# Layer-0 attention phase: softmax reciprocal and layer-norm root moved to ScalarE Ln/Exp, with VectorE, ScalarE and TensorE steps reordered

A Trainium2 kernel in raw Bass, reviewed for correctness before it was run.

## The reference

~~~python
import numpy as np
import jax
import jax.numpy as jnp
def _softmax(x, axis=-1):
    return jax.nn.softmax(x, axis=axis)
def _gelu(x):
    return jax.nn.gelu(x, approximate=True)
def _silu(x):
    return jax.nn.silu(x)
def _sigmoid(x):
    return jax.nn.sigmoid(x)
def _layernorm(x, axis=-1, eps=1e-05):
    m = jnp.mean(x, axis=axis, keepdims=True)
    v = jnp.var(x, axis=axis, keepdims=True)
    return (x - m) / jnp.sqrt(v + eps)
def _scatter_add(tgt, idx, src, axis=0):
    return tgt.at[idx].add(src)
def _segment_sum(src, seg, n):
    return jax.ops.segment_sum(src, seg, n)
kernel_name = 'mk_gnn_preln_d2_gnn_r32_10fe89'
def setup_inputs(seed: int=0):
    np.random.seed(seed)
    _w = jnp.asarray
    def _rec_inputs():
        import jax
        import jax.numpy as jnp
        _gk = jax.random.key(seed)
        x = -0.000202 + 1 * jax.random.normal(jax.random.fold_in(_gk, 1), (50000, 128), jnp.float32)
        src = jax.random.randint(jax.random.fold_in(_gk, 2), (50000,), 0, 50000, jnp.int32)
        dst = jax.random.randint(jax.random.fold_in(_gk, 3), (50000,), 0, 50000, jnp.int32)
        _o = jnp.argsort(dst, stable=True)
        src = src[_o]
        dst = dst[_o]
        edge_attr_64 = 0.000135552 + 1.00015 * jax.random.normal(jax.random.fold_in(_gk, 12), (50000, 64), jnp.float32)
        return (x, src, dst, edge_attr_64)
    x, src, dst, edge_attr_64 = _rec_inputs()
    def _L0_gnn_setup():
        import jax, jax.numpy as jnp
        import numpy as np
        import math
        N, D_IN, H, C = (50000, 128, 4, 32)
        E = 25000
        key = jax.random.key(seed)
        ks = jax.random.split(key, 12)
        s = 0.05
        inp = {'x': jax.random.normal(ks[0], (N, D_IN), dtype=jnp.float32), 'edge_index': jax.random.randint(ks[1], (2, E), 0, N, dtype=jnp.int32), 'Wq': jax.random.normal(ks[2], (D_IN, H * C), dtype=jnp.float32) * s, 'bq': jax.random.normal(ks[3], (H * C,), dtype=jnp.float32) * s, 'Wk': jax.random.normal(ks[4], (D_IN, H * C), dtype=jnp.float32) * s, 'bk': jax.random.normal(ks[5], (H * C,), dtype=jnp.float32) * s, 'Wv': jax.random.normal(ks[6], (D_IN, H * C), dtype=jnp.float32) * s, 'bv': jax.random.normal(ks[7], (H * C,), dtype=jnp.float32) * s, 'Wskip': jax.random.normal(ks[8], (D_IN, H * C), dtype=jnp.float32) * s, 'bskip': jax.random.normal(ks[9], (H * C,), dtype=jnp.float32) * s}
        return inp
    _L0_gnn_all = _L0_gnn_setup()
    _L0_gnn_in = {k: v for k, v in _L0_gnn_all.items() if k in ('Wq', 'bq', 'Wk', 'bk', 'Wv', 'bv', 'Wskip', 'bskip')}
    del _L0_gnn_all
    def _L1_gnn_setup():
        import jax, jax.numpy as jnp
        import numpy as np
        N_NODES = 50000
        N_EDGES = 25000
        D_FEAT = 128
        D_EDGE = 64
        EMBED = 128
        key = jax.random.key(seed)
        ks = jax.random.split(key, 6)
        node_features = jax.random.normal(ks[0], (N_NODES, D_FEAT), dtype=jnp.float32)
        senders = jax.random.randint(ks[1], (N_EDGES,), 0, N_NODES)
        receivers = jax.random.randint(ks[2], (N_EDGES,), 0, N_NODES)
        edge_features = jax.random.normal(ks[3], (N_EDGES, D_EDGE), dtype=jnp.float32)
        W_kernel = jax.random.normal(ks[4], (D_FEAT, 2 * EMBED), dtype=jnp.float32) * (2.0 / (D_FEAT + 2 * EMBED)) ** 0.5
        W_bias = jnp.zeros((2 * EMBED,), dtype=jnp.float32)
        We_kernel = jax.random.normal(ks[5], (D_EDGE, EMBED), dtype=jnp.float32) * (2.0 / (D_EDGE + EMBED)) ** 0.5
        We_bias = jnp.zeros((EMBED,), dtype=jnp.float32)
        return dict(node_features=node_features, senders=senders, receivers=receivers, edge_features=edge_features, W_kernel=W_kernel, W_bias=W_bias, We_kernel=We_kernel, We_bias=We_bias)
    _L1_gnn_all = _L1_gnn_setup()
    _L1_gnn_in = {k: v for k, v in _L1_gnn_all.items() if k in ('W_kernel', 'W_bias', 'We_kernel', 'We_bias')}
    del _L1_gnn_all
    return {'x': x, 'src': src, 'dst': dst, 'edge_attr_64': edge_attr_64, 'L0_gnn_Wq': _L0_gnn_in['Wq'], 'L0_gnn_bq': _L0_gnn_in['bq'], 'L0_gnn_Wk': _L0_gnn_in['Wk'], 'L0_gnn_bk': _L0_gnn_in['bk'], 'L0_gnn_Wv': _L0_gnn_in['Wv'], 'L0_gnn_bv': _L0_gnn_in['bv'], 'L0_gnn_Wskip': _L0_gnn_in['Wskip'], 'L0_gnn_bskip': _L0_gnn_in['bskip'], 'L1_gnn_W_kernel': _L1_gnn_in['W_kernel'], 'L1_gnn_W_bias': _L1_gnn_in['W_bias'], 'L1_gnn_We_kernel': _L1_gnn_in['We_kernel'], 'L1_gnn_We_bias': _L1_gnn_in['We_bias']}
def reference(x, src, dst, edge_attr_64, L0_gnn_Wq, L0_gnn_bq, L0_gnn_Wk, L0_gnn_bk, L0_gnn_Wv, L0_gnn_bv, L0_gnn_Wskip, L0_gnn_bskip, L1_gnn_W_kernel, L1_gnn_W_bias, L1_gnn_We_kernel, L1_gnn_We_bias):
    import jax
    import jax.numpy as jnp
    def _L0_gnn_ref(x, edge_index, Wq, bq, Wk, bk, Wv, bv, Wskip, bskip):
        import jax, jax.numpy as jnp
        import numpy as np
        import math
        N, D_IN, H, C = (50000, 128, 4, 32)
        E = 25000
        n = x.shape[0]
        q = (x @ Wq + bq).reshape(n, H, C)
        k = (x @ Wk + bk).reshape(n, H, C)
        v = (x @ Wv + bv).reshape(n, H, C)
        src, dst = (edge_index[0], edge_index[1])
        alpha = jnp.einsum('ehc,ehc->eh', q[dst], k[src]) / math.sqrt(C)
        amax = jax.ops.segment_max(alpha, dst, num_segments=n)
        ea = jnp.exp(alpha - amax[dst])
        denom = jax.ops.segment_sum(ea, dst, num_segments=n)
        alpha = ea / (denom[dst] + 1e-16)
        out = jax.ops.segment_sum(v[src] * alpha[:, :, None], dst, num_segments=n)
        out = out.reshape(n, H * C)
        out = out + (x @ Wskip + bskip)
        return out
    def _L1_gnn_ref(node_features, senders, receivers, edge_features, W_kernel, W_bias, We_kernel, We_bias):
        import jax, jax.numpy as jnp
        import numpy as np
        N_NODES = 50000
        N_EDGES = 25000
        D_FEAT = 128
        D_EDGE = 64
        EMBED = 128
        num_nodes = node_features.shape[-2]
        hW = node_features @ W_kernel + W_bias
        h_self, h = jnp.split(hW, 2, axis=-1)
        send_edges = h[senders]
        send_edges = send_edges + (edge_features @ We_kernel + We_bias)
        in_degree = jax.ops.segment_sum(jnp.ones_like(receivers), receivers, num_nodes).astype(jnp.float32)
        recv_degree = in_degree[receivers]
        send_edges = send_edges * jnp.clip(recv_degree, 1, None)[..., None]
        nodes = h_self + jax.ops.segment_sum(send_edges, receivers, num_nodes)
        return nodes
    edge_index = jnp.stack([src, dst])
    h = jnp.maximum(_layernorm(x, axis=-1), 0.0)
    x = x + _L0_gnn_ref(h, edge_index, L0_gnn_Wq, L0_gnn_bq, L0_gnn_Wk, L0_gnn_bk, L0_gnn_Wv, L0_gnn_bv, L0_gnn_Wskip, L0_gnn_bskip)
    h = jnp.maximum(_layernorm(x, axis=-1), 0.0)
    x = x + _L1_gnn_ref(h, src, dst, edge_attr_64, L1_gnn_W_kernel, L1_gnn_W_bias, L1_gnn_We_kernel, L1_gnn_We_bias)
    return x
_drawn_inputs = setup_inputs
def setup_inputs(seed=0):
    import zlib
    import numpy as np
    out = dict(_drawn_inputs(seed))
    spreads = {'L1_gnn_W_bias': (0.0, 0.1), 'L1_gnn_We_bias': (0.0, 0.1)}
    factors = {'L0_gnn_Wq': 8.0, 'L0_gnn_bq': 29.984, 'L0_gnn_Wk': 8.0, 'L0_gnn_bk': 64.0}
    for name, (base, spread) in spreads.items():
        noise = np.random.default_rng([zlib.crc32(name.encode()), seed]).standard_normal(out[name].shape)
        drawn = base * np.exp(spread * noise) if base else spread * noise
        out[name] = jnp.asarray(drawn.astype(out[name].dtype))
    for name, factor in factors.items():
        out[name] = (out[name] * factor).astype(out[name].dtype)
    return out
~~~

## The kernel before

This version passed the check below.

Parts that the change does not touch are left out, as marked.

~~~python
from contextlib import ExitStack
import numpy as np
import concourse.bass as bass
from concourse import mybir
from concourse.alu_op_type import AluOpType as ALU
F32 = mybir.dt.float32
BF16 = mybir.dt.bfloat16
I32 = mybir.dt.int32
ACT = mybir.ActivationFunctionType
AX_X = mybir.AxisListType.X
N, D, E, HEADS, DE = 50000, 128, 50000, 4, 64
CH = D // HEADS
NODES = 100
TILES = N // NODES
WIN = 128
B = 10
BATCHES = TILES // B
BH = B * HEADS
GROUP = B * NODES
STAT_SPANS = ((0, 12), (12, 25), (25, 37), (37, BATCHES))
HALF_UP = 12582912.0
EPS = 1e-5
BIG = 3.0e38
SCALE = 1.0 / float(np.sqrt(CH))
ROWS = 125
EROWS = E // ROWS
TG = TILES // ROWS
XW = D + 2
PB = 40
X_SLOTS = 6
KV_SLOTS = 3
PAIRS = PB // 2
LATE = 12
SEG = 2 * (WIN + 1)
EW = DE + 1
RSQRT_BITS = float(0x5F3759DF)
NEWTON = 3
STAT_STEPS = 4 + 3 * NEWTON + 1
EARLY = 2
POOL_STEPS = 6
NEVER = 2.0 * TILES
PARTS = (slice(0, 112), slice(112, ROWS))
LAST_PARTS = (slice(0, 96), slice(96, NODES))
FOURS = ((0, 4), (4, 8), (8, 10))
HALVES = ((0, 5), (5, 10))
N_ITEM = 8
ITEM = {"h0": 1, "h1": 2, "q0": 3, "q1": 4, "m0": 5, "q2": 6, "m1": 7, "m2": 8}
N_SOFT = 8
T_DVE = (STAT_STEPS + 8 + 1 + STAT_STEPS, 5)
T_ACT = (3, 2)
T_PE = (2, 2)
C_DVE = (STAT_STEPS + 16, 3)
C_ACT = (4, 2)
C_PE = (5, 2)
# ... lines 55 to 57 left out
def table_used(n):
    return 5 * (n // 3) + (2, 4, 5)[n % 3] if n >= 0 else 0
def by_act(n):
    return n % 5 == 4 and n // 5 >= LATE
def copied_by_act(n):
    return max(0, (n + 1) // 5 - LATE)
def copied_by_dve(n):
    return n + 1 - copied_by_act(n)
def table_stats_ready(eng, P, b):
    if b // 2 < EARLY:
        eng.wait_ge(P.stat, STAT_STEPS * min(b + 1, 3))
    else:
        eng.wait_ge(P.pool_stat, POOL_STEPS * (b // 2 + 1 - EARLY))
def real(k):
    return 0 <= k < BATCHES
class Turn:
    def __init__(self, eng, i, period, rates):
        self.period = period
        self.base = {per: eng.snap(i * (per * period)) for per in rates}
class Step:
    def __init__(self, k, turn=None):
        self.k, self.turn = k, turn
    def plus(self, n):
        return Step(self.k + n, self.turn)
    def real(self):
        return self.turn is not None or real(self.k)
    def count(self, per, n=0):
# ... lines 85 to 89 left out
def build(nc, x, edges, ea, Wq, bq, Wk, bk, Wv, bv, Ws, bs, W1, b1, We, be, out):
    x1 = nc.dram_tensor("x1_rows", (N, XW), F32, kind="Internal").ap()
    kv_rows = nc.dram_tensor("kv_rows", (N, 2 * D), F32, kind="Internal").ap()
    stat_rows = nc.dram_tensor("stat_rows", (N, 2), F32, kind="Internal").ap()
    seg_rows = nc.dram_tensor("seg_rows", (TILES, SEG), F32, kind="Internal").ap()
    edge_rows = nc.dram_tensor("edge_rows", (E, 2), I32, kind="Internal").ap()
    starts_dram = nc.dram_tensor("window_starts", (2 * TG, ROWS), I32, kind="Internal").ap()
    with ExitStack() as ctx:
        def sb(name, shape, dt=F32):
            return ctx.enter_context(nc.sbuf_tensor("sb_" + name, shape, dt))
        def bank(name):
            return ctx.enter_context(nc.psum_tensor("ps_" + name, [128, 512], F32))
        def sem(name):
            return ctx.enter_context(nc.semaphore(name))
# ... lines 104 to 136 left out
        hn = hn_raw[0:NODES, :].rearrange("n (t c) -> n t c", t=B)
        alpha = sb("alpha", [128, BH])
        segk = sb("segk", [BH, 2, SEG])
        fmax = sb("fmax", [BH, WIN])
        smax = sb("smax", [BH, WIN])
        dl = sb("dl", [BH, WIN])
        er = sb("er", [BH, WIN])
        fsum = sb("fsum", [BH, WIN])
        tot = sb("tot", [BH, WIN])
        tot_e = sb("tot_e", [BH, WIN])
        rtot = sb("rtot", [BH, WIN])
        wr = sb("wr", [BH, WIN])
        st = sb("st", [128, 2, 2 * B, 6])
        ssum = sb("ssum", [128, 2 * B])
        sdif = sb("sdif", [128, 2 * B])
        svar = sb("svar", [128, 2 * B])
        sd2 = sb("sd2", [128, 2 * B])
        sv2 = sb("sv2", [128, 2 * B])
        var = sb("var", [128, 2 * B])
        guess = sb("guess", [128, 2, 2 * B], I32)
        nwt = sb("nwt", [128, 2, 2 * B])
        nstat = sb("nstat", [NODES, TILES, 2])
        pstat = sb("pstat", [ROWS, PB * B, 2])
        pool_st = sb("pool_st", [ROWS, 6, 2 * B])
        minus_half = sb("minus_half", [ROWS, 2 * B])
        src_all = sb("src_all", [128, TILES], I32)
        drel_all = sb("drel_all", [128, TILES])
        wdeg_all = sb("wdeg_all", [128, TILES])
        xp_low = kv_raw[0:ROWS, 0:4 * B * D].rearrange("p (s t c) -> p s t c", s=4, t=B)
        xp_high = hT_raw[0:ROWS, 0:2 * B * D].rearrange("p (s t c) -> p s t c", s=2, t=B)
        kvp_low = kv_raw[0:ROWS, 4 * B * D:].rearrange("p (s t c) -> p s t c", s=2, t=B)
        kvp_high = xn_raw[0:ROWS, 3 * B * D:].rearrange("p (t c) -> p t c", t=B)
# ... lines 169 to 295 left out
        class Table:
            def __init__(self):
# ... lines 298 to 300 left out
                self.bn = s("bn_done")
                self.stat = s("stat_step")
                self.pool_stat = s("stat_step_by_pool")
                self.relu = s("relu_done")
# ... lines 305 to 310 left out
        class Attend:
            def __init__(self):
# ... lines 313 to 321 left out
                self.qe = s("q_gathered")
                self.prod = s("prod_done")
                self.alpha = s("alpha_done")
                self.aT = s("alpha_turned")
                self.soft = s("softmax_step")
                self.exp = s("exp_done")
                self.wT = s("weights_turned")
                self.vw = s("values_weighed")
                self.agg = s("agg_ready")
                self.xo = s("x1_done")
                self.bn = s("bn_done")
                self.stat = s("stat_step")
                self.stored = [s("stored0"), s("stored1")]
        class Message:
# ... lines 336 to 372 left out
        P, A, R = Table(), Attend(), Message()
# ... lines 374 to 408 left out
        def _(sp):
# ... lines 410 to 423 left out
            def stats_out(g):
                sp.wait_ge(P.stat, STAT_STEPS * (EARLY + 1))
                sp.wait_ge(P.pool_stat, POOL_STEPS * (5 * (g + 1) - EARLY))
                nodes = stat_rows[ROWS * NODES * g:ROWS * NODES * (g + 1), :]
# ... lines 428 to 491 left out
            def segments(k):
                wait(sp, A.soft, N_SOFT * (k - 1))
                if k == 0:
                    sp.wait_ge(seg_out, 16)
                rows = seg_rows[B * k:B * (k + 1), :].unsqueeze(1).to_broadcast([B, HEADS, SEG])
                sp.dma_start(segk[:, k % 2, :], rows).then_inc(A.seg[k % 2], 16)
            def store(m):
                sp.wait_ge(A.stat, STAT_STEPS * (m + 1))
                rows = x1[2 * GROUP * m:2 * GROUP * (m + 1), :].rearrange("(s p t) c -> p s (t c)", s=2, t=B)
                slots = slice(2 * (m % 2), 2 * (m % 2) + 2)
                from_xo = xo[:, slots, :, :].rearrange("n s t c -> n s (t c)")
                for r in LAST_PARTS if m == BATCHES // 2 - 1 else (slice(0, NODES),):
                    sp.dma_start(rows[r, :, :], from_xo[r, :, :]).then_inc(A.stored[m % 2], 16)
            def window_registers(k):
# ... lines 506 to 509 left out
            for b in range(PB):
# ... lines 511 to 517 left out
                if b == 14:
                    starts_trip()
                if b % 10 == 0 and b > 0:
                    stats_out(b // 10 - 1)
                if b == 12:
# ... lines 523 to 572 left out
            def features(k, found):
                if k == 0:
                    sp.wait_ge(A.vw, BATCHES)
                wait(sp, R.ae, 2 * (k - 3))
                for t, start in enumerate(found):
# ... lines 578 to 599 left out
            features(1, window_registers(1))
            for k in range(BATCHES + 1):
                if real(k + 2):
                    nodes1(k + 2)
                    features(k + 2, window_registers(k + 2))
                if real(k - 1):
                    store1(k - 1)
            long_tiles(sp, S1, long_rows(S1, x1, XW), long_edges(S1), long_store(S1, out, D))
        @block.gpsimd
        def _(pool):
            pool.memset(ones[:], 1.0).then_inc(const_made, 1)
            pool.memset(ident[:], 0.0).then_inc(const_made, 1)
            pool.iota(iota[:], pattern=[[1, NODES]], base=0, channel_multiplier=0,
                      allow_small_or_imprecise_dtypes=True).then_inc(const_made, 1)
            pool.iota(thr[:], pattern=[[ROWS * NODES, TG]], base=0, channel_multiplier=NODES,
                      allow_small_or_imprecise_dtypes=True).then_inc(const_made, 1)
            pool.iota(tile_no, pattern=[[1, TILES]], base=0, channel_multiplier=0,
                      allow_small_or_imprecise_dtypes=True).then_inc(const_made, 1)
            pool.iota(n0all[:], pattern=[[NODES, TILES]], base=0, channel_multiplier=0,
                      allow_small_or_imprecise_dtypes=True).then_inc(const_made, 1)
            pool.iota(tile_row[:].rearrange("o (b t) -> o b t", t=B), pattern=[[GROUP, BATCHES], [1, B]], base=0,
                      channel_multiplier=0).then_inc(const_made, 1)
            pool.memset(minus_half[:], -0.5).then_inc(const_made, 1)
            pool.wait_ge(const_made, 8)
            pool.affine_select(out=ident[:], in_=ident[:], compare_op=ALU.not_equal, fill=1.0, base=0,
                               pattern=[[-1, 128]], channel_multiplier=1).then_inc(const_made, 1)
            def search_rows():
                pool.wait_ge(search, 4)
                for g in range(TG):
                    pool.indirect_dma_start(out=row_e[:, g, :], out_offset=None, in_=dst_rows,
# ... lines 630 to 638 left out
            def table_stat_math(m):
                sums = st[0:ROWS, m % 2, :, :]
                cols = slice(2 * B * m, 2 * B * (m + 1))
                rstd, shift = pstat[:, cols, 0], pstat[:, cols, 1]
                total, apart, spread, part, both, half = (pool_st[:, n, :] for n in range(6))
                base = POOL_STEPS * (m - EARLY)
                pool.wait_ge(P.bn, 2 * (m + 1))
# ... lines 646 to 653 left out
                pool.wait_ge(P.pool_stat, base + 2)
                pool.tensor_tensor(both, part, apart, ALU.mult).then_inc(P.pool_stat, 1)
                pool.wait_ge(P.pool_stat, base + 3)
                pool.tensor_tensor(both, both, spread, ALU.add).then_inc(P.pool_stat, 1)
                pool.wait_ge(P.pool_stat, base + 4)
                pool.tensor_tensor(rstd, both, minus_half[:], ALU.pow).then_inc(P.pool_stat, 1)
                pool.wait_ge(P.pool_stat, base + 5)
                pool.tensor_tensor(shift, half, rstd, ALU.mult).then_inc(P.pool_stat, 1)
            for m in range(EARLY, PAIRS):
                table_stat_math(m)
# ... lines 664 to 683 left out
            for p in range(KV_SLOTS):
                pool.wait_ge(P.stored[p], 32 * (15 if p == 0 else 13))
            for k in range(BATCHES):
                gathers(k)
# ... lines 688 to 710 left out
        def _(dve):
# ... lines 712 to 716 left out
            dve.memset(bmsg[:], 0.0).then_inc(zeroed, 1)
            dve.memset(st[:], 0.0).then_inc(zeroed, 1)
            dve.memset(lt_st[:], 0.0).then_inc(zeroed, 1)
            dve.memset(lt_ea[:], 0.0).then_inc(zeroed, 1)
            dve.wait_ge(zeroed, 8)
            dve.memset(lt_ea[:, DE:DE + 1], 1.0).then_inc(zeroed, 1)
            def stat_math(n, src, rstd, shift, c, r=128):
                if n == 0:
                    dve.tensor_tensor(ssum[0:r, c], src[:, :, 1], src[:, :, 4], ALU.add)
# ... lines 726 to 746 left out
            def table_stats(b, first, last):
                if first == 0:
                    dve.wait_ge(P.x[b % X_SLOTS], 32 * (b // X_SLOTS + 1))
                    if 0 <= b // 2 - 2 < EARLY:
                        dve.wait_ge(P.stat, STAT_STEPS * (b // 2 - 1) + 1)
                    elif b // 2 - 2 < 0:
                        pass
# ... lines 754 to 759 left out
            def first_stat_step(b, n):
                if n == 0:
                    dve.wait_ge(P.bn, b + 1)
                wait(dve, P.stat, STAT_STEPS * b + n)
                cols = slice(B * b, B * (b + 1))
                stat_math(n, st[0:ROWS, 0, cols, :], pstat[:, cols, 0], pstat[:, cols, 1], slice(0, B), ROWS
                          ).then_inc(P.stat, 1)
            def table_stat_step(m, n):
                if n == 0:
                    dve.wait_ge(P.bn, 2 * (m + 1))
                wait(dve, P.stat, STAT_STEPS * (m + 1) + n)
                cols = slice(2 * B * m, 2 * B * (m + 1))
                stat_math(n, st[0:ROWS, m % 2, :, :], pstat[:, cols, 0], pstat[:, cols, 1], slice(0, 2 * B), ROWS
                          ).then_inc(P.stat, 1)
            def table_rows(b, j):
                n = 5 * b + j
# ... lines 776 to 786 left out
            def search_heads():
                dve.wait_ge(heads_load, 16)
                dve.tensor_copy(heads_f, heads_i).then_inc(search, 1)
            def search_first(n):
                if n < TG:
                    if n == 0:
                        dve.wait_ge(const_made, 9)
                        dve.wait_ge(heads_spread, 1)
                    ins = dve.tensor_scalar(cmp1[:, n, :], banks[6][0:ROWS, 0:EROWS], thr[:, n:n + 1], None, ALU.is_lt)
                    if n == TG - 1:
                        ins.then_inc(search, 1)
                elif n == TG:
                    dve.wait_ge(search, 2)
# ... lines 800 to 1019 left out
            for m in range(PAIRS):
                table_pair(m)
            def members(k, part):
                first, last = ((0, 4), (4, B))[part]
                dve.wait_ge(idx_all, 3)
# ... lines 1025 to 1027 left out
                dve.tensor_tensor(member[:, k % 3, first:last, :],
# ... lines 1029 to 1031 left out
                                  ).then_inc(A.member, 1)
            def scores(k, g):
                first, last = FOURS[g]
                if g == 0:
# ... lines 1036 to 1047 left out
            def soft_step(k, n):
                base = N_SOFT * k
                if n == 0:
                    dve.wait_ge(A.aT, k + 1)
                    dve.wait_ge(A.seg[k % 2], 16 * (k // 2 + 1))
                elif n == 3:
                    dve.wait_ge(A.exp, k + 1)
                else:
                    dve.wait_ge(A.soft, base + n)
                add_row, keep_row = segk[:, k % 2, 0:WIN + 1], segk[:, k % 2, WIN + 1:SEG]
                if n == 0:
                    ins = dve.tensor_tensor_scan(fmax[:], add_row[:, 0:WIN], banks[5][0:BH, 0:WIN], -BIG,
                                                 ALU.add, ALU.max)
                elif n == 1:
                    ins = dve.tensor_tensor_scan(smax[:, ::-1], add_row[:, 1:WIN + 1][:, ::-1], fmax[:, ::-1], -BIG,
                                                 ALU.add, ALU.max)
                elif n == 2:
                    wait(dve, A.exp, k)
                    ins = dve.tensor_tensor(dl[:], banks[5][0:BH, 0:WIN], smax[:], ALU.subtract)
                elif n == 3:
                    ins = dve.tensor_tensor_scan(fsum[:], keep_row[:, 0:WIN], er[:], 0.0, ALU.mult, ALU.add)
                elif n == 4:
                    ins = dve.tensor_tensor_scan(tot[:, ::-1], add_row[:, 1:WIN + 1][:, ::-1], fsum[:, ::-1], -BIG,
                                                 ALU.add, ALU.max)
                elif n == 5:
                    ins = dve.tensor_scalar(tot_e[:], tot[:], 1e-16, None, ALU.add)
                elif n == 6:
                    ins = dve.reciprocal(rtot[:], tot_e[:])
                else:
                    wait(dve, A.wT, k)
                    ins = dve.tensor_tensor(wr[:], er[:], rtot[:], ALU.mult)
                ins.then_inc(A.soft, 1)
            def weigh(k):
                dve.wait_ge(A.wT, k + 1)
                wait(dve, A.agg, 3 * k)
                dve.tensor_tensor(vw.rearrange("e t (h c) -> e (t h) c", h=HEADS),
                                  kvs[:, k % 4, :, D:2 * D].rearrange("e t (h c) -> e t h c", h=HEADS),
                                  banks[5][:, 0:BH].rearrange("e (t h) -> e t h", h=HEADS).unsqueeze(3)
                                  .to_broadcast([128, B, HEADS, CH]), ALU.mult).then_inc(A.vw, 1)
            def finish(k, g):
# ... lines 1088 to 1096 left out
                                  xn[:, k % 5, first:last, :], ALU.add).then_inc(A.xo, 1)
            def x1_stats(k, g):
                first, last = FOURS[g]
                m = k // 2
                dve.wait_ge(A.xo, 3 * k + g + 1)
                if g == 0:
                    wait(dve, A.stat, STAT_STEPS * (m - 2) + 1)
                    if m < 2:
                        dve.wait_ge(P.pool_stat, POOL_STEPS * (PAIRS - EARLY))
                for t in range(first, last):
                    ins = dve.bn_stats(st[0:NODES, m % 2, B * (k % 2) + t, :], xo[:, 2 * (m % 2) + k % 2, t, 0:D])
                if g == 2:
                    ins.then_inc(A.bn, 1)
            def x1_stat_step(m, n):
                if n == 0:
                    dve.wait_ge(A.bn, 2 * (m + 1))
                wait(dve, A.stat, STAT_STEPS * m + n)
                both = xo[:, 2 * (m % 2):2 * (m % 2) + 2, :, :]
                stat_math(n, st[0:NODES, m % 2, :, :], both[:, :, :, D].rearrange("n s t -> n (s t)"),
                          both[:, :, :, D + 1].rearrange("n s t -> n (s t)"), slice(0, 2 * B), NODES
                          ).then_inc(A.stat, 1)
            def step0(k):
                this, prev, nxt = real(k), real(k - 1), real(k + 1)
                m = (k - 3) // 2
                turn = k % 2 == 1 and 0 <= m < BATCHES // 2
                def stats(*numbers):
                    for n in numbers:
                        if turn:
                            x1_stat_step(m, n)
                if this:
                    scores(k, 0)
                stats(0)
                if this:
                    scores(k, 1)
                stats(1)
                if prev:
                    soft_step(k - 1, 0)
                stats(2)
                if prev:
                    soft_step(k - 1, 1)
                stats(3)
                if prev:
                    soft_step(k - 1, 2)
                stats(4)
                if nxt:
                    members(k + 1, 0)
                stats(5)
                if prev:
                    soft_step(k - 1, 3)
                stats(6)
                if prev:
                    soft_step(k - 1, 4)
                stats(7)
                if prev:
                    soft_step(k - 1, 5)
                stats(8)
                if prev:
                    soft_step(k - 1, 6)
                stats(9)
                if prev:
                    soft_step(k - 1, 7)
                stats(10)
                if this:
                    scores(k, 2)
                stats(11)
                if prev:
                    weigh(k - 1)
                stats(12)
                if this:
                    head_sums(k)
                stats(13)
                if nxt:
                    members(k + 1, 1)
                if prev:
                    finish(k - 1, 0)
                    finish(k - 1, 1)
                    x1_stats(k - 1, 0)
                    x1_stats(k - 1, 1)
                    finish(k - 1, 2)
                    x1_stats(k - 1, 2)
            def last_steps():
                k = BATCHES - 1
                m = k // 2
                def stats(n):
                    x1_stat_step(m - 1, n)
                scores(k, 0)
                scores(k, 1)
                for n in range(N_SOFT):
                    soft_step(k - 1, n)
                scores(k, 2)
                stats(0)
                weigh(k - 1)
                stats(1)
                head_sums(k)
                for n in range(N_SOFT):
                    stats(n + 2)
                    soft_step(k, n)
                finish(k - 1, 0)
                finish(k - 1, 1)
                weigh(k)
                finish(k - 1, 2)
                for n in range(10, STAT_STEPS):
                    stats(n)
                    if n < 13:
                        x1_stats(k - 1, n - 10)
                finish(k, 0)
                finish(k, 1)
                x1_stats(k, 0)
                x1_stats(k, 1)
                finish(k, 2)
                x1_stats(k, 2)
                for n in range(STAT_STEPS):
                    x1_stat_step(m, n)
            for k in range(-1, BATCHES - 1):
                step0(k)
            last_steps()
            def members1(k, first, last):
                if first == 0:
                    wait(dve, R.ae, 2 * (k - 3))
                    wait(dve, R.ha, 5 * (k - 3))
                    if k == 1:
                        dve.wait_ge(A.agg, 3 * BATCHES)
                for t in range(first, last):
                    n = B * k + t
# ... lines 1221 to 1313 left out
            def long_chunk0(c, tile, n):
# ... lines 1315 to 1320 left out
                for m in range(STAT_STEPS):
                    dve.wait_ge(S.dve, n * C_DVE[0] + (4 + m))
                    stat_math(m, lt_st[:, 1:2, :], lt_rstd[:, 1:2], lt_shift[:, 1:2], slice(1, 2)).then_inc(S.dve, 1)
                dve.wait_ge(S.act, n * C_ACT[0] + 3)
                dve.tensor_tensor(lt_prod, banks[4][0:ROWS, 0:D], lt_kv[:, 0:D], ALU.mult).then_inc(S.dve, 1)
# ... lines 1326 to 1358 left out
            def long_finish0(i, tile, n):
# ... lines 1360 to 1362 left out
                dve.wait_ge(S.dve_tile, base + 1)
                dve.reciprocal(lt_rden[:], lt_den[:]).then_inc(S.dve_tile, 1)
                dve.wait_ge(S.dve_tile, base + 2)
                dve.tensor_tensor(lt_xo[:, 0:D].rearrange("n (h c) -> n h c", h=HEADS),
# ... lines 1367 to 1381 left out
            def long_finish1(i, tile, n):
# ... lines 1383 to 1385 left out
                dve.scalar_tensor_tensor(lt_xo[:, 0:D], acc[:, 0:D], lt_deg[:], lt_skip,
                                         ALU.mult, ALU.add).then_inc(S1.dve_tile, 1)
            dve.wait_ge(A.vw, BATCHES)
            dve.memset(eaw[:, :, :, DE:DE + 1], 1.0).then_inc(ones_set, 1)
            dve.wait_ge(A.qe, 3 * BATCHES)
            dve.memset(aeT[DE:DE + 2, :, :, :], 1.0).then_inc(ones_set, 1)
            members1(0, 0, B)
            long_tiles(dve, S0, long_node_stats(S0), long_chunk0, long_finish0)
            dve.wait_ge(long_done[0], 1)
            dve.wait_ge(ones_set, 2)
            for k in range(BATCHES + 1):
                step1(k)
            long_tiles(dve, S1, long_node_stats(S1), long_chunk1, long_finish1)
        @block.scalar
        def _(act):
            def table_relu(b, t):
# ... lines 1402 to 1405 left out
                nc.scalar.activation(hp[:, b % 2, t, :], xp(b)[:, t, :], ACT.Relu,
                                     scale=pstat[:, n, 0:1], bias=pstat[:, n, 1:2]).then_inc(P.relu, 1)
            def table_turned(b, g):
                n = 3 * b + g
# ... lines 1410 to 1414 left out
            def table_last_rows(b):
                n = 5 * b + 4
                act.wait_ge(P.kv, n + 1)
                act.wait_ge(P.stored[b % KV_SLOTS], 32 * (b // KV_SLOTS))
                nc.scalar.copy(kvp(b)[:, 8:10, :],
                               banks[2 + n % 4][0:ROWS, :].rearrange("p (t c) -> p t c", t=2)).then_inc(P.kv_act, 1)
            act.wait_ge(const_made, 9)
            nc.scalar.activation(er[0:1, 0:1], ones[0:1, 0:1], ACT.Exp)
            for b in range(PB + 1):
                for t in range(B):
                    if b < PB:
                        table_relu(b, t)
                    if t == 1 and b > 0:
                        table_turned(b - 1, 2)
                    if t == 5 and b < PB:
                        table_turned(b, 0)
                    if t == 7 and b > 0 and by_act(5 * (b - 1) + 4):
                        table_last_rows(b - 1)
                    if t == 9 and b < PB:
                        table_turned(b, 1)
            def relu(k, t):
# ... lines 1436 to 1443 left out
                nc.scalar.activation(hn[:, t, :], xn[:, k % 5, t, :], ACT.Relu,
                                     scale=nstat[:, n, 0:1], bias=nstat[:, n, 1:2]).then_inc(A.relu, 1)
            def copy_h(k, i):
                first, last = HALVES[i]
# ... lines 1448 to 1462 left out
                nc.scalar.copy(memberT[:, k % 2, first:last, :],
                               banks[(1, 0, 1)[g]][0:NODES, 0:(last - first) * WIN]
                               .rearrange("n (t e) -> n t e", e=WIN)).then_inc(A.evac, 1)
            def exps(k):
                act.wait_ge(A.soft, N_SOFT * k + 3)
                nc.scalar.activation(er[:], dl[:], ACT.Exp, scale=SCALE).then_inc(A.exp, 1)
            def relus(k, first, last):
                for t in range(first, last):
                    if real(k):
                        relu(k, t)
            def step0(k):
                nxt = real(k + 1)
                if nxt:
                    copy_h(k + 1, 0)
                    copy_h(k + 1, 1)
                relus(k + 2, 0, 1)
                if real(k - 1):
                    exps(k - 1)
                if nxt:
                    copy_q(k + 1, 0)
                relus(k + 2, 1, 3)
                if nxt:
                    copy_q(k + 1, 1)
                relus(k + 2, 3, 4)
                if nxt:
                    copy_member(k + 1, 0)
                relus(k + 2, 4, 5)
                if nxt:
                    copy_q(k + 1, 2)
                relus(k + 2, 5, 8)
                if nxt:
                    copy_member(k + 1, 1)
                relus(k + 2, 8, 9)
                if nxt:
                    copy_member(k + 1, 2)
                relus(k + 2, 9, 10)
            for k in range(-2, BATCHES + 1):
                step0(k)
            def relu1(k, t):
                if t == 0:
                    act.wait_ge(R.xn[k % 4], 16 * (k // 4 + 1))
                if t % 5 == 0:
                    act.wait_ge(R.xs[k % 4][t // 5], 16 * 5 * (k // 4 + 1))
                if t % 2 == 0:
                    wait(act, R.ha, 5 * (k - 1) + t // 2 + 1)
                nc.scalar.activation(hn1[:, t, :], xn1[:, k % 4, t, 0:D], ACT.Relu,
                                     scale=xn1[:, k % 4, t, D:D + 1], bias=xn1[:, k % 4, t, D + 1:XW]
                                     ).then_inc(R.relu, 1)
                nc.scalar.activation(hs1[:, t, :], xs1[:, k % 4, t, 0:D], ACT.Relu,
                                     scale=xs1[:, k % 4, t, D:D + 1], bias=xs1[:, k % 4, t, D + 1:XW]
                                     ).then_inc(R.relu, 1)
            def long_turned_rows(S):
                def before(i, tile, n):
                    if S is S0:
                        act.wait_ge(S.dve_tile, i * T_DVE[0] + (1 + STAT_STEPS))
                        scale, bias = lt_rstd[0:NODES, 0:1], lt_shift[0:NODES, 0:1]
                    else:
                        act.wait_ge(S.dve_tile, i * T_DVE[1] + 2)
                        act.wait_ge(S.rows, i * 16)
                        scale, bias = lt_xn[:, D:D + 1], lt_xn[:, D + 1:XW]
                    nc.scalar.activation(lt_hn, lt_xn[:, 0:D], ACT.Relu, scale=scale, bias=bias
                                         ).then_inc(S.act_tile, 1)
                    act.wait_ge(S.pe_tile, i * T_PE[S.n] + 1)
# ... lines 1526 to 1530 left out
            def long_chunk0(c, tile, n):
                act.wait_ge(S0.dve, n * C_DVE[0] + (STAT_STEPS + 4))
                nc.scalar.activation(lt_hs, lt_xs[:, 0:D], ACT.Relu, scale=lt_rstd[0:ROWS, 1:2],
                                     bias=lt_shift[0:ROWS, 1:2]).then_inc(S0.act, 1)
                act.wait_ge(S0.pe, n * C_PE[0] + 1)
                nc.scalar.copy(lt_hsT, banks[0][:, 0:ROWS])
                nc.scalar.copy(lt_memberT, banks[7][0:NODES, 0:ROWS]).then_inc(S0.act, 1)
                act.wait_ge(S0.pe, n * C_PE[0] + 2)
                nc.scalar.copy(lt_kv, banks[3][0:ROWS, 0:2 * D]).then_inc(S0.act, 1)
                act.wait_ge(S0.dve, n * C_DVE[0] + (STAT_STEPS + 4 + 9))
                nc.scalar.activation(rescale[:], max_step[:], ACT.Exp, scale=SCALE)
                nc.scalar.activation(lt_vw[:, D:D + HEADS], lt_dl[:], ACT.Exp, scale=SCALE).then_inc(S0.act, 1)
            def long_chunk1(c, tile, n):
                act.wait_ge(S1.dve, n * C_DVE[1] + 2)
                act.wait_ge(S1.gathered, n * 16)
                nc.scalar.activation(lt_hs, lt_xs[:, 0:D], ACT.Relu, scale=lt_xs[:, D:D + 1],
                                     bias=lt_xs[:, D + 1:XW]).then_inc(S1.act, 1)
                act.wait_ge(S1.pe, n * C_PE[1] + 1)
                nc.scalar.copy(lt_aggT[:], banks[3][:, 0:2 * NODES].rearrange("c (s n) -> c s n", s=2)
# ... lines 1550 to 1557 left out
        def _(pe):
# ... lines 1559 to 1602 left out
                if n == 2:
                    pe.wait_ge(idx_all, 1)
                for g in range(TG):
                    ins = nc.tensor.transpose(banks[6 + n % 2][:, g * ROWS:(g + 1) * ROWS],
                                              (src_f, drel_f, cnt_f)[n][:, g, :], ident[0:ROWS, 0:ROWS])
                ins.then_inc(idx_turned, 1)
            pe.wait_ge(const_made, 9)
            pe.wait_ge(w0_load, 16 * 4)
            for b in range(PB):
                if b == 4:
                    pe.wait_ge(search, 1)
                    nc.tensor.matmul(banks[6][0:ROWS, 0:EROWS], ones[0:1, 0:ROWS], heads_f, start=True, stop=True
                                     ).then_inc(heads_spread, 1)
# ... lines 1616 to 1647 left out
            def project_q(k, g):
# ... lines 1649 to 1662 left out
                ins.then_inc(A.item, 1)
            def turn_member(k, g):
                first, last = FOURS[g]
                pe.wait_ge(A.member, 2 * k + (1, 2, 2)[g])
# ... lines 1667 to 1682 left out
            def turn_alpha(k):
                pe.wait_ge(A.alpha, k + 1)
                wait(pe, A.vw, k)
                nc.tensor.transpose(banks[5][0:BH, 0:WIN], alpha[:], ident[:]).then_inc(A.aT, 1)
            def turn_weights(k):
                pe.wait_ge(A.soft, N_SOFT * (k + 1))
                nc.tensor.transpose(banks[5][:, 0:BH], wr[:], ident[0:BH, 0:BH]).then_inc(A.wT, 1)
            def skip(k, g):
                first, last = FOURS[g]
# ... lines 1692 to 1711 left out
            def step0(k):
                this, prev, nxt = real(k), real(k - 1), real(k + 1)
                if nxt:
                    turn_h(k + 1, 0)
                    turn_h(k + 1, 1)
                    project_q(k + 1, 0)
                if this:
                    gather_q(k, 2)
                if nxt:
                    project_q(k + 1, 1)
                    turn_member(k + 1, 0)
                    project_q(k + 1, 2)
                if prev:
                    turn_weights(k - 1)
                    skip(k - 1, 0)
                    skip(k - 1, 1)
                    aggregate(k - 1, 0)
                    aggregate(k - 1, 1)
                    skip(k - 1, 2)
                    aggregate(k - 1, 2)
                if this:
                    turn_alpha(k)
                if nxt:
                    turn_member(k + 1, 1)
                    turn_member(k + 1, 2)
                    gather_q(k + 1, 0)
                    gather_q(k + 1, 1)
            def last_steps():
                k = BATCHES - 1
                gather_q(k, 2)
                turn_weights(k - 1)
# ... lines 1743 to 1755 left out
                aggregate(k, 2)
            for k in range(-1, BATCHES - 1):
                step0(k)
            last_steps()
# ... lines 1760 to 1880 left out
_ORDER = ["x", "edges", "edge_attr_64", "L0_gnn_Wq", "L0_gnn_bq", "L0_gnn_Wk", "L0_gnn_bk", "L0_gnn_Wv", "L0_gnn_bv",
          "L0_gnn_Wskip", "L0_gnn_bskip", "L1_gnn_W_kernel", "L1_gnn_W_bias", "L1_gnn_We_kernel", "L1_gnn_We_bias"]
def kernel(**inputs):
# ... lines 1884 to 1890 left out
    args = [nc.dram_tensor(n, a.shape, mybir.dt.from_np(a.dtype), kind="ExternalInput").ap() for n, a in ins.items()]
    out = nc.dram_tensor("out_rows", (N, D), F32, kind="ExternalOutput").ap()
# ... lines 1893 to 1897 left out
~~~

## The change

The change shortens VectorE's work in the layer-0 loop. The reciprocal of the softmax sums becomes `exp(-ln(tot + 1e-16))` on ScalarE. The reciprocal root for the x1 layer norm becomes `exp(-0.5 ln var)` on ScalarE followed by one Newton step, so seven steps replace fourteen. VectorE and TensorE are reordered to hide the round trips: the second half of `members` and the last two member transposes move ahead of `weigh` and `aggregate`.

~~~diff
--- before.py
+++ after.py
@@ -35,8 +35,9 @@
 EW = DE + 1
 RSQRT_BITS = float(0x5F3759DF)
 NEWTON = 3
 STAT_STEPS = 4 + 3 * NEWTON + 1
+X1_STEPS = 7
 EARLY = 2
 POOL_STEPS = 6
 NEVER = 2.0 * TILES
 PARTS = (slice(0, 112), slice(112, ROWS))
@@ -44,9 +45,9 @@
 FOURS = ((0, 4), (4, 8), (8, 10))
 HALVES = ((0, 5), (5, 10))
 N_ITEM = 8
 ITEM = {"h0": 1, "h1": 2, "q0": 3, "q1": 4, "m0": 5, "q2": 6, "m1": 7, "m2": 8}
-N_SOFT = 8
+N_SOFT = 6
 T_DVE = (STAT_STEPS + 8 + 1 + STAT_STEPS, 5)
 T_ACT = (3, 2)
 T_PE = (2, 2)
 C_DVE = (STAT_STEPS + 16, 3)
@@ -142,9 +143,9 @@
         dl = sb("dl", [BH, WIN])
         er = sb("er", [BH, WIN])
         fsum = sb("fsum", [BH, WIN])
         tot = sb("tot", [BH, WIN])
-        tot_e = sb("tot_e", [BH, WIN])
+        log_tot = sb("log_tot", [BH, WIN])
         rtot = sb("rtot", [BH, WIN])
         wr = sb("wr", [BH, WIN])
         st = sb("st", [128, 2, 2 * B, 6])
         ssum = sb("ssum", [128, 2 * B])
@@ -154,12 +155,15 @@
         sv2 = sb("sv2", [128, 2 * B])
         var = sb("var", [128, 2 * B])
         guess = sb("guess", [128, 2, 2 * B], I32)
         nwt = sb("nwt", [128, 2, 2 * B])
+        log_var = sb("log_var", [NODES, 2 * B])
+        root = sb("root", [NODES, 2 * B])
         nstat = sb("nstat", [NODES, TILES, 2])
         pstat = sb("pstat", [ROWS, PB * B, 2])
         pool_st = sb("pool_st", [ROWS, 6, 2 * B])
         minus_half = sb("minus_half", [ROWS, 2 * B])
+        tiny = sb("tiny", [BH, 1])
         src_all = sb("src_all", [128, TILES], I32)
         drel_all = sb("drel_all", [128, TILES])
         wdeg_all = sb("wdeg_all", [128, TILES])
         xp_low = kv_raw[0:ROWS, 0:4 * B * D].rearrange("p (s t c) -> p s t c", s=4, t=B)
@@ -324,8 +328,10 @@
                 self.alpha = s("alpha_done")
                 self.aT = s("alpha_turned")
                 self.soft = s("softmax_step")
                 self.exp = s("exp_done")
+                self.root = s("reciprocal_root_step")
+                self.inverse = s("inverse_sums_step")
                 self.wT = s("weights_turned")
                 self.vw = s("values_weighed")
                 self.agg = s("agg_ready")
                 self.xo = s("x1_done")
@@ -495,9 +501,9 @@
                     sp.wait_ge(seg_out, 16)
                 rows = seg_rows[B * k:B * (k + 1), :].unsqueeze(1).to_broadcast([B, HEADS, SEG])
                 sp.dma_start(segk[:, k % 2, :], rows).then_inc(A.seg[k % 2], 16)
             def store(m):
-                sp.wait_ge(A.stat, STAT_STEPS * (m + 1))
+                sp.wait_ge(A.stat, X1_STEPS * (m + 1))
                 rows = x1[2 * GROUP * m:2 * GROUP * (m + 1), :].rearrange("(s p t) c -> p s (t c)", s=2, t=B)
                 slots = slice(2 * (m % 2), 2 * (m % 2) + 2)
                 from_xo = xo[:, slots, :, :].rearrange("n s t c -> n s (t c)")
                 for r in LAST_PARTS if m == BATCHES // 2 - 1 else (slice(0, NODES),):
@@ -619,9 +625,10 @@
                       allow_small_or_imprecise_dtypes=True).then_inc(const_made, 1)
             pool.iota(tile_row[:].rearrange("o (b t) -> o b t", t=B), pattern=[[GROUP, BATCHES], [1, B]], base=0,
                       channel_multiplier=0).then_inc(const_made, 1)
             pool.memset(minus_half[:], -0.5).then_inc(const_made, 1)
-            pool.wait_ge(const_made, 8)
+            pool.memset(tiny[:], 1e-16).then_inc(const_made, 1)
+            pool.wait_ge(const_made, 9)
             pool.affine_select(out=ident[:], in_=ident[:], compare_op=ALU.not_equal, fill=1.0, base=0,
                                pattern=[[-1, 128]], channel_multiplier=1).then_inc(const_made, 1)
             def search_rows():
                 pool.wait_ge(search, 4)
@@ -789,9 +796,9 @@
                 dve.tensor_copy(heads_f, heads_i).then_inc(search, 1)
             def search_first(n):
                 if n < TG:
                     if n == 0:
-                        dve.wait_ge(const_made, 9)
+                        dve.wait_ge(const_made, 10)
                         dve.wait_ge(heads_spread, 1)
                     ins = dve.tensor_scalar(cmp1[:, n, :], banks[6][0:ROWS, 0:EROWS], thr[:, n:n + 1], None, ALU.is_lt)
                     if n == TG - 1:
                         ins.then_inc(search, 1)
@@ -1051,8 +1058,10 @@
                     dve.wait_ge(A.aT, k + 1)
                     dve.wait_ge(A.seg[k % 2], 16 * (k // 2 + 1))
                 elif n == 3:
                     dve.wait_ge(A.exp, k + 1)
+                elif n == 5:
+                    dve.wait_ge(A.inverse, 2 * (k + 1))
                 else:
                     dve.wait_ge(A.soft, base + n)
                 add_row, keep_row = segk[:, k % 2, 0:WIN + 1], segk[:, k % 2, WIN + 1:SEG]
                 if n == 0:
@@ -1068,12 +1077,8 @@
                     ins = dve.tensor_tensor_scan(fsum[:], keep_row[:, 0:WIN], er[:], 0.0, ALU.mult, ALU.add)
                 elif n == 4:
                     ins = dve.tensor_tensor_scan(tot[:, ::-1], add_row[:, 1:WIN + 1][:, ::-1], fsum[:, ::-1], -BIG,
                                                  ALU.add, ALU.max)
-                elif n == 5:
-                    ins = dve.tensor_scalar(tot_e[:], tot[:], 1e-16, None, ALU.add)
-                elif n == 6:
-                    ins = dve.reciprocal(rtot[:], tot_e[:])
                 else:
                     wait(dve, A.wT, k)
                     ins = dve.tensor_tensor(wr[:], er[:], rtot[:], ALU.mult)
                 ins.then_inc(A.soft, 1)
@@ -1099,9 +1104,9 @@
                 first, last = FOURS[g]
                 m = k // 2
                 dve.wait_ge(A.xo, 3 * k + g + 1)
                 if g == 0:
-                    wait(dve, A.stat, STAT_STEPS * (m - 2) + 1)
+                    wait(dve, A.stat, X1_STEPS * (m - 2) + 1)
                     if m < 2:
                         dve.wait_ge(P.pool_stat, POOL_STEPS * (PAIRS - EARLY))
                 for t in range(first, last):
                     ins = dve.bn_stats(st[0:NODES, m % 2, B * (k % 2) + t, :], xo[:, 2 * (m % 2) + k % 2, t, 0:D])
@@ -1109,13 +1114,26 @@
                     ins.then_inc(A.bn, 1)
             def x1_stat_step(m, n):
                 if n == 0:
                     dve.wait_ge(A.bn, 2 * (m + 1))
-                wait(dve, A.stat, STAT_STEPS * m + n)
+                if n == 3:
+                    dve.wait_ge(A.root, 2 * (m + 1))
+                else:
+                    wait(dve, A.stat, X1_STEPS * m + n)
                 both = xo[:, 2 * (m % 2):2 * (m % 2) + 2, :, :]
-                stat_math(n, st[0:NODES, m % 2, :, :], both[:, :, :, D].rearrange("n s t -> n (s t)"),
-                          both[:, :, :, D + 1].rearrange("n s t -> n (s t)"), slice(0, 2 * B), NODES
-                          ).then_inc(A.stat, 1)
+                rstd, shift = (both[:, :, :, D + i].rearrange("n s t -> n (s t)") for i in range(2))
+                square, part, v = nwt[0:NODES, 0, :], nwt[0:NODES, 1, :], var[0:NODES, :]
+                if n < 3:
+                    ins = stat_math(n, st[0:NODES, m % 2, :, :], rstd, shift, slice(0, 2 * B), NODES)
+                elif n == 3:
+                    ins = dve.tensor_tensor(square, root[:], root[:], ALU.mult)
+                elif n == 4:
+                    ins = dve.scalar_tensor_tensor(part, square, -0.5, v, ALU.mult, ALU.mult)
+                elif n == 5:
+                    ins = dve.scalar_tensor_tensor(rstd, part, 1.5, root[:], ALU.add, ALU.mult)
+                else:
+                    ins = stat_math(STAT_STEPS - 1, None, rstd, shift, slice(0, 2 * B), NODES)
+                ins.then_inc(A.stat, 1)
             def step0(k):
                 this, prev, nxt = real(k), real(k - 1), real(k + 1)
                 m = (k - 3) // 2
                 turn = k % 2 == 1 and 0 <= m < BATCHES // 2
@@ -1133,41 +1151,30 @@
                     soft_step(k - 1, 0)
                 stats(2)
                 if prev:
                     soft_step(k - 1, 1)
-                stats(3)
                 if prev:
                     soft_step(k - 1, 2)
-                stats(4)
                 if nxt:
                     members(k + 1, 0)
-                stats(5)
                 if prev:
                     soft_step(k - 1, 3)
-                stats(6)
                 if prev:
                     soft_step(k - 1, 4)
-                stats(7)
+                stats(3)
+                stats(4)
+                stats(5)
+                if this:
+                    scores(k, 2)
                 if prev:
                     soft_step(k - 1, 5)
-                stats(8)
-                if prev:
-                    soft_step(k - 1, 6)
-                stats(9)
-                if prev:
-                    soft_step(k - 1, 7)
-                stats(10)
-                if this:
-                    scores(k, 2)
-                stats(11)
+                stats(6)
+                if nxt:
+                    members(k + 1, 1)
                 if prev:
                     weigh(k - 1)
-                stats(12)
                 if this:
                     head_sums(k)
-                stats(13)
-                if nxt:
-                    members(k + 1, 1)
                 if prev:
                     finish(k - 1, 0)
                     finish(k - 1, 1)
                     x1_stats(k - 1, 0)
@@ -1180,33 +1187,33 @@
                 def stats(n):
                     x1_stat_step(m - 1, n)
                 scores(k, 0)
                 scores(k, 1)
+                stats(0)
+                stats(1)
+                stats(2)
                 for n in range(N_SOFT):
                     soft_step(k - 1, n)
                 scores(k, 2)
-                stats(0)
                 weigh(k - 1)
-                stats(1)
                 head_sums(k)
                 for n in range(N_SOFT):
-                    stats(n + 2)
+                    if n + 3 < X1_STEPS:
+                        stats(n + 3)
                     soft_step(k, n)
                 finish(k - 1, 0)
                 finish(k - 1, 1)
                 weigh(k)
                 finish(k - 1, 2)
-                for n in range(10, STAT_STEPS):
-                    stats(n)
-                    if n < 13:
-                        x1_stats(k - 1, n - 10)
+                for g in range(3):
+                    x1_stats(k - 1, g)
                 finish(k, 0)
                 finish(k, 1)
                 x1_stats(k, 0)
                 x1_stats(k, 1)
                 finish(k, 2)
                 x1_stats(k, 2)
-                for n in range(STAT_STEPS):
+                for n in range(X1_STEPS):
                     x1_stat_step(m, n)
             for k in range(-1, BATCHES - 1):
                 step0(k)
             last_steps()
@@ -1417,9 +1424,9 @@
                 act.wait_ge(P.kv, n + 1)
                 act.wait_ge(P.stored[b % KV_SLOTS], 32 * (b // KV_SLOTS))
                 nc.scalar.copy(kvp(b)[:, 8:10, :],
                                banks[2 + n % 4][0:ROWS, :].rearrange("p (t c) -> p t c", t=2)).then_inc(P.kv_act, 1)
-            act.wait_ge(const_made, 9)
+            act.wait_ge(const_made, 10)
             nc.scalar.activation(er[0:1, 0:1], ones[0:1, 0:1], ACT.Exp)
             for b in range(PB + 1):
                 for t in range(B):
                     if b < PB:
@@ -1465,8 +1472,18 @@
                                .rearrange("n (t e) -> n t e", e=WIN)).then_inc(A.evac, 1)
             def exps(k):
                 act.wait_ge(A.soft, N_SOFT * k + 3)
                 nc.scalar.activation(er[:], dl[:], ACT.Exp, scale=SCALE).then_inc(A.exp, 1)
+            def inverse_sums(k):
+                act.wait_ge(A.soft, N_SOFT * k + 5)
+                nc.scalar.activation(log_tot[:], tot[:], ACT.Ln, bias=tiny[:]).then_inc(A.inverse, 1)
+                act.wait_ge(A.inverse, 2 * k + 1)
+                nc.scalar.activation(rtot[:], log_tot[:], ACT.Exp, scale=-1.0).then_inc(A.inverse, 1)
+            def roots(m):
+                act.wait_ge(A.stat, X1_STEPS * m + 3)
+                nc.scalar.activation(log_var[:], var[0:NODES, :], ACT.Ln).then_inc(A.root, 1)
+                act.wait_ge(A.root, 2 * m + 1)
+                nc.scalar.activation(root[:], log_var[:], ACT.Exp, scale=-0.5).then_inc(A.root, 1)
             def relus(k, first, last):
                 for t in range(first, last):
                     if real(k):
                         relu(k, t)
@@ -1477,12 +1494,15 @@
                     copy_h(k + 1, 1)
                 relus(k + 2, 0, 1)
                 if real(k - 1):
                     exps(k - 1)
+                if k % 2 == 1 and 0 <= (k - 3) // 2 < BATCHES // 2:
+                    roots((k - 3) // 2)
+                relus(k + 2, 1, 3)
+                if real(k - 1):
+                    inverse_sums(k - 1)
                 if nxt:
                     copy_q(k + 1, 0)
-                relus(k + 2, 1, 3)
-                if nxt:
                     copy_q(k + 1, 1)
                 relus(k + 2, 3, 4)
                 if nxt:
                     copy_member(k + 1, 0)
@@ -1497,8 +1517,9 @@
                     copy_member(k + 1, 2)
                 relus(k + 2, 9, 10)
             for k in range(-2, BATCHES + 1):
                 step0(k)
+            roots(BATCHES // 2 - 1)
             def relu1(k, t):
                 if t == 0:
                     act.wait_ge(R.xn[k % 4], 16 * (k // 4 + 1))
                 if t % 5 == 0:
@@ -1605,9 +1626,9 @@
                 for g in range(TG):
                     ins = nc.tensor.transpose(banks[6 + n % 2][:, g * ROWS:(g + 1) * ROWS],
                                               (src_f, drel_f, cnt_f)[n][:, g, :], ident[0:ROWS, 0:ROWS])
                 ins.then_inc(idx_turned, 1)
-            pe.wait_ge(const_made, 9)
+            pe.wait_ge(const_made, 10)
             pe.wait_ge(w0_load, 16 * 4)
             for b in range(PB):
                 if b == 4:
                     pe.wait_ge(search, 1)
@@ -1724,17 +1745,19 @@
                 if prev:
                     turn_weights(k - 1)
                     skip(k - 1, 0)
                     skip(k - 1, 1)
+                if nxt:
+                    turn_member(k + 1, 1)
+                    turn_member(k + 1, 2)
+                if prev:
                     aggregate(k - 1, 0)
                     aggregate(k - 1, 1)
                     skip(k - 1, 2)
                     aggregate(k - 1, 2)
                 if this:
                     turn_alpha(k)
                 if nxt:
-                    turn_member(k + 1, 1)
-                    turn_member(k + 1, 2)
                     gather_q(k + 1, 0)
                     gather_q(k + 1, 1)
             def last_steps():
                 k = BATCHES - 1
~~~

## The check

The check is the build for the chip, then a run in the instruction-level simulator with its race detector on. The run must end, and the outputs must be finite and agree with the reference within bounds. The ways it can end:

A. it passes
B. a data race: two accesses to the same memory (SBUF, PSUM or DRAM) that nothing orders, a PSUM bank conflict among them
C. a semaphore race: a wait that different increments can meet, or an increment or clear that is not ordered with a wait and can change what the wait sees
D. deadlock or hang: instructions wait on each other for ever, whether the build finds the cycle, the simulator stops, or the run times out
E. NaN or inf turns up in an output or on the way
F. wrong values: finite, but they differ from the reference by more than the check allows
G. a read of memory that was never written or still holds another tile's data, or an access out of bounds
H. the build refuses the kernel: no space, an operand or instruction that the hardware rules do not allow, or a check of the builder such as low-precision accumulation
I. the chip stops the program with an error

## The review, before the run

**Softmax chain (`A.soft`, now 6 per batch).** Steps 0 to 4 bring the count to 6k+5, which is what `inverse_sums` waits for (`N_SOFT * k + 5`). Step 5 waits `A.inverse` at 2(k+1), so VectorE cannot run past ScalarE.
- `tot` is rewritten by step 4 of k+1, after step 5 of k saw both ScalarE instructions finish.
- `log_tot` and `rtot` are rewritten only after soft reaches 6(k+1)+5, which is past the reader `wr = er * rtot`.
- Ln to Exp on ScalarE is fenced by `act.wait_ge(A.inverse, 2 * k + 1)`.
- `er` is overwritten at soft 6(k+1)+3, after step 5 of k.
- `segments`, `turn_weights` and `exps` use `N_SOFT` by name.

**x1 statistics (`A.stat`, now 7 per pair).** Steps 0 to 2 give 7m+3, and `roots(m)` waits for exactly that. Step 3 waits `A.root` at 2(m+1). Steps 4 to 6 wait 7m+4, 7m+5 and 7m+6.
- `var` is next written at step 2 of m+1, after step 3 of m saw the Ln done.
- `root` is last read at step 5 of m, and rewritten only after 7(m+1)+3.
- `ssum` is read at step 6 and rewritten behind a wait for 7(m+1).
- `store` and the `st` reuse wait in `x1_stats` were rescaled.

**Trip counts.** `BATCHES` is 50, so there are 25 pairs. ScalarE calls `roots` at odd k from 3 to 49 (m = 0..23), then once more for 24. VectorE covers m = 0..22 in `step0`, then 23 and 24 in `last_steps`. `exps` and `inverse_sums` each cover 0..49.

**Deadlock.** ScalarE now holds `copy_q(k+1, 0)` behind `inverse_sums(k-1)`, so TensorE's `project_q(k+1, 2)` waits for soft(k-1, 4). Before that step VectorE needs `scores(k, 0)`, `scores(k, 1)`, `A.aT` and `members(k+1, 0)`; the TensorE work for these was issued in step k-1. `scores(k, 2)` needs `gather_q(k, 2)`, which TensorE issues before `project_q(k+1, 1)`. `turn_member(k+1, 1)` now precedes `aggregate(k-1)`, and VectorE issues `members(k+1, 1)` before `weigh(k-1)`, so no cycle forms. In `last_steps`, `stats(0..2)` precede soft(48), so `roots(23)` can run before `inverse_sums(48)`.

**Item order and PSUM.** TensorE still issues h0, h1, q0, q1, m0, q2, m1, m2 and ScalarE evacuates in that order, so `A.item` and `A.evac` counts hold. Member banks (1, 0, 1) fit a three-bank rotation, where m1 needs q1 evacuated and m2 needs m0. ScalarE can provide both without `aggregate`. Bank 5 keeps its guards. Two engines on one bank and quadrant would raise a collision, per the Trainium skill's PSUM page, but no new pair appears.

**`member` reuse.** The slot for k+1 was last read by `aggregate(k-2)`. VectorE's `finish(k-2, 2)` in the preceding step consumes that result, so the earlier `members(k+1, 1)` is still ordered.

**Constants.** `tiny` adds one increment: nine before `affine_select`, ten after. The visible waits in `search_first`, ScalarE and TensorE were raised to 10, and Pool's to 9.

**Numerics.** Each segment's maximum contributes exp(0) = 1, so `tot` is at least about 1 and Ln is finite. `var` is a variance plus epsilon, hence positive. The new steps compute root·(1.5 − 0.5·var·root²), the correct Newton form. The ScalarE page of the Trainium skill gives exp errors in the hundreds of ULP, about 1e-5 relative, and Newton squares that away for the root.

**Uninitialised reads and shapes.** `tiny` is [40, 1] against 40 rows. `log_var` and `root` are [100, 20], matching `var[0:NODES, :]`, whose columns step 2 should fill. `stat_math(STAT_STEPS - 1, None, ...)` is safe if the final step reads only `ssum` and `rstd`.

**Least trusted.** The hidden waits inside `turn_member` deserve the least trust, since the TensorE order changed around them. Next come the hidden `stat_math` body, and SBUF room for about 170 extra bytes per partition plus two semaphores.

Chances: A 0.80, B 0.05, C 0.02, D 0.05, E 0.01, F 0.03, G 0.01, H 0.03, I 0.00.

Forecast: A

## The result

The version passed the check. It also gave the right result on a Trainium2 chip.

## Why

The run passed, so each point below is the ordering that the printed lines give. The slips named are not run.

**ScalarE's place for `inverse_sums`.** On VectorE, `soft_step(k-1, 5)` waits `dve.wait_ge(A.inverse, 2 * (k + 1))`, so each batch now needs a second round trip through ScalarE, besides the one for `exps`.
- On ScalarE, `inverse_sums(k - 1)` stands before all of `copy_q` and `copy_member`.
- It needs soft steps 0 to 4. The TensorE work that they and the `scores` ahead of them need, `gather_q(k, 0)`, `gather_q(k, 1)` and `turn_alpha(k-1)`, were issued in TensorE's previous step.
- Suppose it stood after `copy_member(k + 1, 1)`. That copy needs `turn_member(k + 1, 1)`, which TensorE issues after `turn_weights(k - 1)`. `turn_weights` waits for all six soft steps, and the sixth waits for `inverse_sums`. That is a cycle.

**The end of the x1 statistics.** ScalarE calls `roots` at odd k from 3 to 49, so m runs 0 to 23. The line after the loop adds m = 24.
- On ScalarE at k = 49, `roots(23)` comes before `inverse_sums(48)`, and it waits for `A.stat` at 7·23 + 3 = 164.
- In `last_steps`, VectorE runs `stats(0)` to `stats(2)` of pair 23 before the softmax loop for batch 48.
- In the old placement, `stats(0)` came after that loop. VectorE would stop at `soft_step(48, 5)`, waiting for `A.inverse` at 98. ScalarE would stop earlier in its own order, at `roots(23)`, waiting for a step that VectorE has not reached.

**The rescaled reuse wait.** `wait(dve, A.stat, X1_STEPS * (m - 2) + 1)` had to change with the step count.
- With 14 left in it, `x1_stats(8, 0)` in `step0(9)` would wait for 14·2 + 1 = 29.
- Pairs 0 to 3 have given 28 by then, and pair 4 starts in `step0(11)`. VectorE would wait for itself.

**TensorE's new order.** `turn_member(k + 1, 1)` waits for both halves of `members(k + 1)` and now precedes `aggregate(k - 1, 0)`.
- On VectorE, `members(k + 1, 1)` precedes `finish(k - 1, 0)`. If it followed, `finish` would wait for an aggregate queued behind the transpose that needs `members`.
- ScalarE writes `memberT` for k+1 only after TensorE's transposes of that step. These follow `gather_q(k - 1, 2)`, the slot's last reader.

**Buffers between the two engines.**
- `tot`: VectorE's next write follows step 5 of the batch before, which waited until both ScalarE instructions had finished.
- `rtot`: ScalarE's next write waits for `N_SOFT * k + 5`, past the previous reader.
- `log_tot` and `log_var`: the waits for `2 * k + 1` and `2 * m + 1` put Ln before Exp.
- `root`: it is rewritten only after 7m + 3, past step 5 of the pair before.

**Constants.** Pool makes nine increments before `affine_select` and ten after. The waits in `search_first`, ScalarE and TensorE all read 10. With a 9 left in TensorE, that wait would no longer cover `affine_select`, the last write to `ident`.

**Numerics.** Steps 3 to 5 compute root·(1.5 − 0.5·var·root²), which roughly squares the relative error of the table result. The softmax reciprocal has no such correction. Its error goes straight into the weights, and the comparison accepted it. Each segment's maximum adds exp(0), so `tot` stays near or above 1 and Ln is finite.

**Not settled.** The bodies of `stat_math`, `members`, `turn_member`, `copy_q`, `gather_q`, `aggregate` and `finish` are left out in part or whole, so their bank and slot waits are inferred from the pass. The size of the output error is not shown, nor whether Exp and Ln share one loaded table set.

## On a chip

A simulator pass leaves open whether the right table is loaded: the Trainium skill (ScalarE: Activation LUTs) says a function missing from the loaded set writes wrong values without a fault. The reported Trainium2 run gave the right result, which closes this for that run; it does not show the margin.

## The review in hindsight

The forecast was right. The deciding step was walking the three engines in program order. "In `last_steps`, `stats(0..2)` precede soft(48), so `roots(23)` can run before `inverse_sums(48)`" found a place where the old order would have hung. The trip count for `roots`, with its extra call for pair 24, closed the tail.

Two points were left short. "VectorE issues `members(k+1, 1)` before `weigh(k-1)`, so no cycle forms" holds, but asks for more than the argument needs: `weigh(k-1)` does not need `aggregate(k-1)`. What matters is that `members(k + 1, 1)` stands before `finish(k - 1, 0)`.

The numerics paragraph says that Newton removes the error for the root. It does not say that the softmax reciprocal keeps its error, so the case for the weights was left unargued.

## What to carry to other kernels

When work moves from one engine to another, write out each engine's program order around the new round trip, and do it again for the epilogue, where the loop's order does not hold. When a step count changes, recompute every wait that multiplies it, reuse waits included, and compare it with the largest count reached at that point. When a constant is added to a counted setup, recheck every wait on that counter against the increments it must cover. Where a table function replaces arithmetic, ask which results get a correction step and which do not.
